# A change to a kernel

A Trainium2 kernel in Tile for eight cores. Each change is traced through the code before it is run; then its result is given, and at the end why.

## The inputs

From the reference program:

~~~python
kernel_name = 'mk_conv_seq_d2_conv_nchw512_3912d8'
~~~

The reference program's inputs, by name, type and shape, before any split over the cores:

~~~text
x: bfloat16 [8, 512, 32, 32]
L0_conv_Wq: bfloat16 [512, 512]
L0_conv_bq: bfloat16 [512]
L0_conv_Wk: bfloat16 [512, 512]
L0_conv_bk: bfloat16 [512]
L0_conv_Wv: bfloat16 [512, 512]
L0_conv_bv: bfloat16 [512]
L0_conv_Wo: bfloat16 [512, 512]
L0_conv_bo: bfloat16 [512]
L0_conv_Wsp: bfloat16 [8, 512]
L0_conv_bsp: bfloat16 [8]
L0_conv_Wse1: bfloat16 [32, 512]
L0_conv_bse1: bfloat16 [32]
L0_conv_Wse2: bfloat16 [512, 32]
L0_conv_bse2: bfloat16 [512]
L0_conv_gamma: bfloat16 [512]
L0_conv_beta: bfloat16 [512]
L1_conv_PE: bfloat16 [32, 32, 32]
L1_conv_Wq: bfloat16 [256, 512]
L1_conv_bq: bfloat16 [256]
L1_conv_Wk: bfloat16 [256, 512]
L1_conv_bk: bfloat16 [256]
L1_conv_Wv: bfloat16 [512, 512]
L1_conv_bv: bfloat16 [512]
L1_conv_W1: bfloat16 [512, 512]
L1_conv_b1: bfloat16 [512]
L1_conv_W2: bfloat16 [512, 512]
L1_conv_b2: bfloat16 [512]
~~~

## The kernel

This version passes the check below.

~~~python
import math
from contextlib import ExitStack
import ml_dtypes
import numpy as np
from concourse import mybir
from concourse.libnrt import PhysicalAddress, get_dma_mask_from_physical, logical_to_physical_core_id
BF = mybir.dt.bfloat16
F32 = mybir.dt.float32
AF = mybir.ActivationFunctionType
OP = mybir.AluOpType
AX = mybir.AxisListType
NT = 8
CT = 4
H = 8
def input_shard_spec():
    return {"x": (("core_a", "core_b", "hbm"), None, None, None)}
def _pool_tables():
    n = np.arange(1024)
    r, c = n // 32, n % 32
    pm = np.zeros((1024, 49), np.float32)
    up = np.zeros((49, 1024), np.float32)
    for i in range(7):
        r0, r1 = math.floor(i * 32 / 7), math.ceil((i + 1) * 32 / 7)
        for j in range(7):
            c0, c1 = math.floor(j * 32 / 7), math.ceil((j + 1) * 32 / 7)
            pm[(r >= r0) & (r < r1) & (c >= c0) & (c < c1), i * 7 + j] = 1.0
    cell = (r * 7 // 32) * 7 + (c * 7 // 32)
    up[cell, n] = 1.0
    return pm, up
SCALE0 = 0.125
SCALE1 = 1.0 / math.sqrt(32.0)
def send_piece(tc, cc, sem, dst_ap, src_ap, first, stores):
    for arm in tc.SwitchCoreId([mybir.EngineType.Pool, mybir.EngineType.SP], n=256):
        rank = arm.logical % 8
        if rank == 0:
            if first:
                cc.wait_entry_barrier(synchronizes=[dst_ap(None)])
            inc = 0
            for r in range(1, 8):
                src = logical_to_physical_core_id(arm.logical + r, arm.node_id_4, trn_type="TRN2")
                inc += bin(get_dma_mask_from_physical(src, arm.pa.phys)).count("1")
            cc.wait_inc(sem, inc, acquire=[dst_ap(None)])
            stores()
        else:
            dst = logical_to_physical_core_id(arm.logical - rank, arm.node_id_4, trn_type="TRN2")
            pa = PhysicalAddress.from_phys(dst, node_id=arm.node_id_4)
            cc.remote_dma(dst_ap(rank), src_ap, remote_sem=sem, pid=pa.pnc, routing_id=pa.rid,
                          dma_engine_mask=get_dma_mask_from_physical(arm.pa.phys, dst))
def kernel(tc, ins, outs):
    nc = tc.nc
    out = outs[0]
    pm_np, up_np = _pool_tables()
    pm_d = nc.inline_tensor(np.ascontiguousarray(pm_np.reshape(8, 128, 49).transpose(1, 0, 2)), name="pm_tab")
    up_d = nc.inline_tensor(up_np.astype(ml_dtypes.bfloat16), name="up_tab")
    id_d = nc.inline_tensor(np.eye(128).astype(ml_dtypes.bfloat16), name="id_tab")
    hm_np = np.zeros((128, 2), np.float32)
    for i in range(2):
        hm_np[(np.arange(128) % 64) // 32 == i, i] = 1.0
    hmask_d = nc.inline_tensor(hm_np, name="hmask_tab")
    def mm(*a, **k):
        return tc.keep_in_program_order(nc.tensor.matmul(*a, **k))
    def trn(*a):
        return tc.keep_in_program_order(nc.tensor.transpose(*a))
    with ExitStack() as es:
        cp = es.enter_context(tc.sbuf_pool(name="const", bufs=1))
        ep = es.enter_context(tc.sbuf_pool(name="epool", bufs=14))
        sp = es.enter_context(tc.sbuf_pool(name="small", bufs=2))
        ps_av = es.enter_context(tc.psum_pool(name="ps_av", bufs=1))
        ps0 = ExitStack()
        ps_s = ps0.enter_context(tc.psum_pool(name="ps_s0", bufs=2))
        ps_pj = ps0.enter_context(tc.psum_pool(name="ps_pj", bufs=2))
        def slot(dt=F32):
            return ps_s.tile([128, 2, 512] if dt == F32 else [128, 4, 512], dt, tag="s", name="s")
        def bank(dt=F32):
            if ps_pj is None:
                return slot(dt)
            return ps_pj.tile([128, 1, 512] if dt == F32 else [128, 2, 512], dt, tag="pj", name="pj")
        xs = cp.tile([128, CT, 1024], BF, name="xs", tag="tx")
        xin = ins["x"].rearrange("b (t p) h w -> p (b t) (h w)", p=128)
        for t in range(CT):
            (nc.sync if t % 2 == 0 else nc.scalar).dma_start(out=xs[:, t, :], in_=xin[:, t, :])
        wse1 = cp.tile([32, 512], BF, name="wse1")
        nc.sync.dma_start(out=wse1[:], in_=ins["L0_conv_Wse1"][:, :])
        ident = cp.tile([128, 128], BF, name="ident")
        nc.scalar.dma_start(out=ident[:], in_=id_d[:, :])
        wse2 = cp.tile([128, CT, 32], BF, name="wse2")
        nc.scalar.dma_start(out=wse2[:], in_=ins["L0_conv_Wse2"].rearrange("(t p) j -> p t j", p=128))
        wT = {}
        for nm in ["L0_conv_Wq", "L0_conv_Wk", "L0_conv_Wv", "L0_conv_Wo", "L1_conv_Wq", "L1_conv_Wk",
                   "L1_conv_Wv", "L1_conv_W1", "L1_conv_W2"]:
            ro = ins[nm].shape[0]
            w = cp.tile([128, CT, ro], BF, name="wT_" + nm, tag="tw_" + nm)
            nc.sync.dma_start_transpose(out=w[:, :, :], in_=ins[nm][:, :])
            wT[nm] = w
        col = {}
        vcols = {}
        def load_vecs(tag, vecs):
            n = sum(k for _, k in vecs)
            vrow = cp.tile([n, 128], BF, name="vrow" + tag)
            o = 0
            for name, k in vecs:
                if k == 2:
                    for c in range(2):
                        for d in range(2):
                            nc.gpsimd.dma_start(out=vrow[o:o + 2, d * 64 + c * 32:d * 64 + c * 32 + 32],
                                                in_=ins[name].rearrange("(k c d e) -> c d k e", k=2, c=2, d=2)[c, d])
                else:
                    nc.gpsimd.dma_start(out=vrow[o:o + k, :], in_=ins[name].rearrange("(k p) -> k p", p=128))
                col[name] = (tag, o)
                o += k
            return vrow
        def turn_vecs(tag, vrow):
            n = vrow.shape[0]
            p = bank(BF)
            trn(p[:, 0, 0:n], vrow[:, :], ident[0:n, 0:n])
            vcols[tag] = cp.tile([128, n], F32, name="vcol" + tag)
            nc.vector.tensor_copy(vcols[tag][:], p[:, 0, 0:n])
        def vc(name, t, k=1):
            tag, o = col[name]
            return vcols[tag][:, o + t:o + t + k]
        vrow_a = load_vecs("a", [("L0_conv_bse2", 4), ("L0_conv_bq", 4), ("L0_conv_bk", 4)])
        bse1 = cp.tile([32, 1], BF, name="bse1")
        nc.gpsimd.dma_start(out=bse1[:], in_=ins["L0_conv_bse1"].rearrange("(p f) -> p f", f=1))
        wsp = cp.tile([8, 512], BF, name="wsp")
        nc.gpsimd.dma_start(out=wsp[:], in_=ins["L0_conv_Wsp"][:, :])
        rows = cp.tile([1, 512 * 2 + 8], BF, name="rows")
        nc.gpsimd.dma_start(out=rows[:, 1024:1032], in_=ins["L0_conv_bsp"].rearrange("(o f) -> o f", o=1))
        pm = cp.tile([128, NT, 49], F32, name="pm", tag="toT")
        nc.gpsimd.dma_start(out=pm[:], in_=pm_d[:, :, :])
        up = cp.tile([49, 1024], BF, name="up")
        nc.gpsimd.dma_start(out=up[:], in_=up_d[:, :])
        vrow_b = load_vecs("b", [("L0_conv_bv", 4), ("L0_conv_gamma", 4), ("L0_conv_beta", 4), ("L1_conv_b1", 4),
                                 ("L1_conv_b2", 4), ("L1_conv_bq", 2), ("L1_conv_bk", 2)])
        for i, nm in enumerate(["L0_conv_bo", "L1_conv_bv"]):
            nc.gpsimd.dma_start(out=rows[:, 512 * i:512 * (i + 1)], in_=ins[nm].rearrange("(o f) -> o f", o=1))
        hmask = cp.tile([128, 2], F32, name="hmask")
        nc.gpsimd.dma_start(out=hmask[:], in_=hmask_d[:, :])
        k1 = cp.tile([128, 2, 1024], BF, name="k1")
        for t in range(2):
            for j in range(4):
                nc.gpsimd.dma_start(out=k1[32 * j:32 * j + 32, t, :], in_=ins["L1_conv_PE"].rearrange("d h w -> d (h w)"))
        ones = cp.tile([1, 128], BF, name="ones")
        nc.vector.memset(ones[:], 1.0)
        e8 = cp.tile([1, 128], BF, name="e8")
        nc.vector.memset(e8[:], 0.0)
        nc.vector.memset(e8[:, 8:9], 1.0)
        xpow = cp.tile([128, 1], F32, name="xpow")
        nc.vector.memset(xpow[:], -0.5)
        mrow = cp.tile([128, 1024], BF, name="mrow")
        mv = cp.tile([128, CT, 128], BF, name="mv")
        psum_x = cp.tile([128, CT], F32, name="psum_x")
        xf = cp.tile([128, CT, 1024], BF, name="xf", tag="txf")
        for t in range(CT):
            nc.vector.tensor_scalar(xf[:, t, :], xs[:, t, :], 1.0, 0.0, OP.mult, OP.add, accum_out=psum_x[:, t:t + 1])
        w_ps = slot(BF)
        for t in range(CT):
            trn(w_ps[:, 0, t * 32:(t + 1) * 32], wse1[:, t * 128:(t + 1) * 128], ident[0:32, 0:32])
        for t in range(CT):
            trn(w_ps[0:32, 2, t * 128:(t + 1) * 128], wse2[:, t, :], ident[:, :])
        wse1T = cp.tile([128, CT, 32], BF, name="wse1T")
        nc.scalar.copy(wse1T[:], w_ps[:, 0, 0:128].rearrange("p (t k) -> p t k", t=CT))
        wse2T = cp.tile([32, 512], BF, name="wse2T")
        nc.scalar.copy(wse2T[:], w_ps[0:32, 2, :])
        turn_vecs("a", vrow_a)
        w3_ps = slot(BF)
        for t in range(CT):
            trn(w3_ps[:, 0, t * 8:t * 8 + 8], wsp[:, t * 128:(t + 1) * 128], ident[0:8, 0:8])
        wspT = cp.tile([128, CT, 8], BF, name="wspT")
        nc.scalar.copy(wspT[:], w3_ps[:, 0, 0:32].rearrange("p (t k) -> p t k", t=CT))
        pooled = cp.tile([128, CT], BF, name="pooled")
        nc.vector.tensor_scalar(pooled[:], psum_x[:], 1.0 / 1024, None, OP.mult)
        h_ps = slot()
        for t in range(CT):
            mm(h_ps[0:32, 0, 0:1], wse1T[:, t, :], pooled[:, t:t + 1], start=t == 0, stop=t == CT - 1)
        h1 = cp.tile([32, 1], BF, name="h1")
        nc.vector.tensor_scalar(h1[:], h_ps[0:32, 0, 0:1], bse1[:], 0.0, OP.add, OP.max)
        for t in range(CT):
            mm(h_ps[:, 1, t:t + 1], wse2T[:, t * 128:(t + 1) * 128], h1[:], start=True, stop=True)
        cw = cp.tile([128, CT], F32, name="cw")
        nc.vector.tensor_tensor(cw[:], h_ps[:, 1, 0:CT], vc("L0_conv_bse2", 0, 4), OP.add)
        nc.scalar.activation(cw[:], cw[:], AF.Tanh, scale=0.5)
        nc.vector.tensor_scalar(cw[:], cw[:], 0.5, 0.5, OP.mult, OP.add)
        for t in (0, 3, 1, 2):
            if t == 3:
                nc.scalar.activation(xf[:, t, :], xs[:, t, :], AF.Copy, scale=cw[:, t:t + 1])
            else:
                nc.vector.tensor_scalar(xf[:, t, :], xs[:, t, :], cw[:, t:t + 1], None, OP.mult)
        sp_ps = slot()
        for n in range(NT):
            for t in range(CT):
                mm(sp_ps[:, 0, n * 8:n * 8 + 8], xs[:, t, n * 128:(n + 1) * 128], wspT[:, t, :],
                   start=(n == 0 and t == 0), stop=False, skip_group_check=True)
        for n in range(NT):
            mm(sp_ps[:, 0, n * 8:n * 8 + 8], ones[:, 0:128], rows[:, 1024:1032], start=False, stop=True, skip_group_check=True)
        th = cp.tile([128, 64], F32, name="th")
        nc.scalar.activation(th[:], sp_ps[:, 0, 0:64], AF.Tanh, scale=0.5)
        mgb = cp.tile([49, 8], BF, name="mgb")
        mtok = cp.tile([128, NT, H], F32, name="mtok")
        minv = cp.tile([128, NT, H], F32, name="minv")
        def mask_cells():
            p = bank()
            for n in range(NT):
                mm(p[0:49, 0, 0:8], pm[:, n, :], th[:, n * 8:n * 8 + 8], start=n == 0, stop=n == NT - 1)
            nc.vector.tensor_scalar(mgb[:], p[0:49, 0, 0:8], 0.0, None, OP.is_gt)
        def mask_tokens():
            p = bank()
            for n in range(NT):
                mm(p[:, 0, n * 8:n * 8 + 8], up[:, n * 128:(n + 1) * 128], mgb[:], start=True, stop=True)
            nc.vector.tensor_copy(mtok[:], p[:, 0, 0:64].rearrange("p (n h) -> p n h", n=NT))
            nc.vector.tensor_copy(v0[:, :, :, 64:65], mtok[:].unsqueeze(3))
            nc.vector.tensor_scalar(minv[:], mtok[:], -1.0, 1.0, OP.mult, OP.add)
        def mask_rows():
            nc.vector.memset(mrow[:], 1.0)
            for c in range(2):
                p = bank()
                mm(p[0:8, 0, :], mgb[:], up[:, c * 512:(c + 1) * 512], start=True, stop=True)
                nc.vector.tensor_scalar(mrow[0:8, c * 512:(c + 1) * 512], p[0:8, 0, :], -1.0, 1.0, OP.mult, OP.add)
        qk0 = cp.tile([128, 2, CT, 1024], BF, name="qk0", tag="tqk0")
        q0, k0 = qk0[:, 0], qk0[:, 1]
        v01 = cp.tile([128, NT * H * 65 + NT * 512], BF, name="v01", tag="tv01")
        v0 = v01[:, 0:NT * H * 65].rearrange("p (m h d) -> p m h d", m=NT, h=H)
        v1 = v01[:, NT * H * 65:].rearrange("p (m c) -> p m c", m=NT)
        est = cp.tile([128, 16, 2, 512], BF, name="est", tag="tbig")
        X1 = cp.tile([128, CT, 1024], BF, name="X1")
        qz = cp.tile([128, 2, 2, 1024], BF, name="qz")
        oT = cp.tile([128, CT, 1024], BF, name="oT", tag="toT")
        u9 = cp.tile([128, 512], BF, name="u9")
        bvb = cp.tile([128, 512], BF, name="bvb")
        wqk1 = {}
        denall = cp.tile([128, 2, CT, 2, 4], F32, name="denall")
        sum0 = cp.tile([128, CT, 4, 2, 2], F32, name="sum0")
        sum1 = cp.tile([128, CT, 4, 2], F32, name="sum1")
        def hsl(a):
            return slice(a * 512, (a + 1) * 512)
        def proj0(p, b, dst, w, bn, t, c, act=False):
            for ct in range(CT):
                mm(p[:, b, :], wT[w][:, ct, t * 128:(t + 1) * 128], xf[:, ct, hsl(c)], start=ct == 0, stop=ct == CT - 1)
            yield
            if act:
                nc.scalar.activation(dst[:, t, hsl(c)], p[:, b, :], AF.Identity, bias=vc(bn, t))
            else:
                nc.vector.tensor_scalar(dst[:, t, hsl(c)], p[:, b, :], vc(bn, t), None, OP.add)
        def q_0(p, b, t, c, act=False):
            return proj0(p, b, q0, "L0_conv_Wq", "L0_conv_bq", t, c, act)
        def k_0(p, b, t, c, act=False):
            return proj0(p, b, k0, "L0_conv_Wk", "L0_conv_bk", t, c, act)
        def v_0(p, b, m):
            for ct in range(CT):
                mm(p[:, b, :], xf[:, ct, m * 128:(m + 1) * 128], wT["L0_conv_Wv"][:, ct, :], start=ct == 0, stop=ct == CT - 1)
            yield
            mb = mtok[:, m, :].unsqueeze(2).to_broadcast([128, H, 64])
            nc.vector.tensor_tensor(v0[:, m, :, 0:64], p[:, b, :].rearrange("p (h d) -> p h d", h=H), mb, OP.mult)
            vdone.add(m)
        vdone = set()
        def mean_rows(p, b):
            xmean = cp.tile([128, CT], BF, name="xmean")
            nc.vector.tensor_tensor(xmean[:], pooled[:], cw[:], OP.mult)
            for t in range(CT):
                for ct in range(CT):
                    mm(p[:, b, t:t + 1], wT["L0_conv_Wv"][:, ct, t * 128:(t + 1) * 128], xmean[:, ct:ct + 1],
                       start=ct == 0, stop=ct == CT - 1)
            yield
            nc.vector.memset(mv[:], 0.0)
            for t in range(CT):
                for j in range(2):
                    nc.vector.tensor_copy(mv[64 * j:64 * j + 64, t, 2 * t + j:2 * t + j + 1], p[64 * j:64 * j + 64, b, t:t + 1])
                nc.vector.tensor_copy(mv[:, t, 8:9], vc("L0_conv_bv", t))
        def u_rows(p, b):
            for ct in range(CT):
                mm(p[:, b, :], mv[:, ct, :], wT["L0_conv_Wo"][:, ct, :], start=ct == 0, stop=False)
            mm(p[:, b, :], e8[:], rows[:, 0:512], start=False, stop=True)
            yield
            nc.vector.tensor_copy(u9[:], p[:, b, :])
        def bv_rows(p, b):
            mm(p[:, b, :], ones[:, 0:128], rows[:, 512:1024], start=True, stop=True)
            yield
            nc.vector.tensor_copy(bvb[:], p[:, b, :])
        def prep_l1():
            for nm in ("L1_conv_Wq", "L1_conv_Wk"):
                w = cp.tile([128, CT, 256], BF, name="wp_" + nm)
                src = wT[nm][:].rearrange("p t (k c d e) -> p t k c d e", k=2, c=2, d=2)
                dst = w[:].rearrange("p t (k d c e) -> p t k d c e", k=2, c=2, d=2)
                for t in range(CT):
                    for k in range(2):
                        for c in range(2):
                            nc.gpsimd.tensor_copy(dst[:, t, k, :, c, :], src[:, t, k, c, :, :])
                wqk1[nm] = w
            for t in range(2):
                for i in range(2):
                    nc.vector.tensor_scalar(qz[:, t, i, :], k1[:, t, :], vc("L1_conv_bq", t), hmask[:, i:i + 1], OP.add, OP.mult)
                nc.vector.tensor_scalar(k1[:, t, :], k1[:, t, :], vc("L1_conv_bk", t), None, OP.add)
        at = {}
        atT = {}
        yn = {}
        def half_tiles(a):
            at[a] = cp.tile([128, 4, 512], BF, name=f"at{a}", tag="tat")
            atT[a] = cp.tile([128, CT, 512], BF, name=f"atT{a}", tag=f"tatT{a}")
            yn[a] = cp.tile([128, 4, 512], BF, name=f"yn{a}", tag="tyn")
        def s_0(u):
            a, t, m = u
            s = slot()
            ms = slice(m * 128, (m + 1) * 128)
            for j in range(2):
                mm(s[:, j, :], k0[64 * j:64 * j + 64, t, ms], q0[64 * j:64 * j + 64, t, hsl(a)], start=True, stop=True)
            e = ep.tile([128, 2, 512], BF, tag="e", name="e")
            nc.scalar.activation(e[:], s[:], AF.Exp, scale=SCALE0)
            return e
        def av_0(a, t, m, e, av):
            for n in range(4):
                for j in range(2):
                    mm(av[:, j, n * 65:n * 65 + 65], e[:, j, n * 128:(n + 1) * 128], v0[:, m, 2 * t + j, :],
                       start=(m == 0 and n == 0), stop=m == NT - 1, skip_group_check=True)
        def fin_0(a, t, av):
            avv = av[:, :, 0:260].rearrange("p b (n d) -> p b n d", n=4)
            den = denall[:, a, t]
            mi = minv[:, 4 * a:4 * a + 4, 2 * t:2 * t + 2].rearrange("p n h -> p h n")
            mk = mtok[:, 4 * a:4 * a + 4, 2 * t:2 * t + 2].rearrange("p n h -> p h n")
            nc.vector.tensor_tensor(den, avv[:, :, :, 64], mi, OP.add)
            r = sp.tile([128, 2, 4], F32, tag="r", name="r")
            nc.vector.reciprocal(r[:], den)
            nc.vector.tensor_tensor(r[:], r[:], mk, OP.mult)
            nc.vector.tensor_tensor(
                at[a][:, :, t * 128:(t + 1) * 128].rearrange("p n (h d) -> p h n d", h=2), avv[:, :, :, 0:64],
                r[:].unsqueeze(3).to_broadcast([128, 2, 4, 64]), OP.mult)
        def tr_at(p, b, a, t):
            for n in range(4):
                trn(p[:, b, n * 128:(n + 1) * 128], at[a][:, n, t * 128:(t + 1) * 128], ident[:])
            yield
            nc.vector.tensor_copy(atT[a][:, t, :], p[:, b, :])
        def wo_ln(p, b, a, n):
            ns = slice((4 * a + n) * 128, (4 * a + n + 1) * 128)
            y = p[:, b, :]
            mm(y, mrow[:, ns], u9[:], start=True, stop=False, skip_group_check=True)
            for ct in range(CT):
                mm(y[:, ct * 128:(ct + 1) * 128], xf[:, ct, ns], ident[:], start=False, stop=False, skip_group_check=True)
            for ct in range(CT):
                mm(y, atT[a][:, ct, n * 128:(n + 1) * 128], wT["L0_conv_Wo"][:, ct, :], start=False, stop=ct == CT - 1, skip_group_check=True)
            yield
            st = sp.tile([128, 6], F32, tag="st", name="st")
            nc.vector.bn_stats(st[:], y)
            mvv = sp.tile([128, 2], F32, tag="mvv", name="mvv")
            nc.vector.bn_aggr(mvv[:], st[:])
            rs = sp.tile([128, 1], F32, tag="rs", name="rs")
            nc.vector.tensor_scalar(rs[:], mvv[:, 1:2], 1e-5, None, OP.add)
            nc.gpsimd.tensor_tensor(rs[:], rs[:], xpow[:], OP.pow)
            nc.vector.tensor_scalar(yn[a][:, n, :], y, mvv[:, 0:1], rs[:], OP.subtract, OP.mult)
        def tr_x1(p, b, a, ct):
            for n in range(4):
                trn(p[:, b, n * 128:(n + 1) * 128], yn[a][:, n, ct * 128:(ct + 1) * 128], ident[:])
            yield
            nc.vector.tensor_scalar(X1[:, ct, hsl(a)], p[:, b, :], vc("L0_conv_gamma", ct), vc("L0_conv_beta", ct), OP.mult, OP.add)
        def proj1(p, b, nm, t, c):
            for ct in range(CT):
                mm(p[:, b, :], wqk1[nm][:, ct, t * 128:(t + 1) * 128], X1[:, ct, hsl(c)], start=ct == 0, stop=ct == CT - 1)
        def q_1(p, b, t, c):
            proj1(p, b, "L1_conv_Wq", t, c)
            yield
            for i in range(2):
                qd = qz[:, t, i, hsl(c)]
                nc.vector.scalar_tensor_tensor(qd, p[:, b, :], hmask[:, i:i + 1], qd, OP.mult, OP.add)
        def k_1(p, b, t, c):
            proj1(p, b, "L1_conv_Wk", t, c)
            yield
            nc.vector.tensor_tensor(k1[:, t, hsl(c)], p[:, b, :], k1[:, t, hsl(c)], OP.add)
        def v_1(p, b, m):
            for ct in range(CT):
                mm(p[:, b, :], X1[:, ct, m * 128:(m + 1) * 128], wT["L1_conv_Wv"][:, ct, :], start=ct == 0, stop=ct == CT - 1)
            yield
            nc.vector.tensor_tensor(v1[:, m, :], p[:, b, :], bvb[:], OP.add)
        def s_1pair(hp, m, c, e):
            t, i = divmod(hp, 2)
            s = slot()
            ms = slice(m * 128, (m + 1) * 128)
            for j in range(2):
                mm(s[:, j, :], k1[64 * j:64 * j + 64, t, ms], qz[64 * j:64 * j + 64, t, i, hsl(c)], start=True, stop=True)
            nc.scalar.activation(e, s[:], AF.Exp, scale=SCALE1)
        def sums(hp, m, e, part):
            for j in range(2):
                jk = sp.tile([128, 512], BF, tag="jk", name="jk", bufs=1)
                nc.vector.tensor_scalar(jk[:], e[:, j, :], 1.0, 0.0, OP.mult, OP.add, accum_out=sum0[:, hp, m, j, part:part + 1])
        def s_1full(hp, m):
            t, i = divmod(hp, 2)
            ms = slice(m * 128, (m + 1) * 128)
            s = [slot(), slot()]
            for c in range(2):
                for j in range(2):
                    mm(s[j][:, c, :], k1[64 * j:64 * j + 64, t, ms], qz[64 * j:64 * j + 64, t, i, hsl(c)], start=True, stop=True)
            es_ = []
            for j in range(2):
                e = ep.tile([128, 2, 512], BF, tag="e", name="e")
                nc.scalar.activation(e[:], s[j][:], AF.Exp, scale=SCALE1, accum_out=sum1[:, hp, m - 4, j:j + 1])
                es_.append(e)
            return es_
        vn = {}
        def vscale0(hp):
            sm = sp.tile([128, 4, 2], F32, tag="sm", name="sm")
            nc.vector.tensor_tensor(sm[:], sum0[:, hp, :, :, 0], sum0[:, hp, :, :, 1], OP.add)
            nc.vector.reciprocal(sm[:], sm[:])
            w = cp.tile([128, 8, 2, 64], BF, tag="tw_L1_conv_W" + "qk"[hp % 2], name="vn")
            nc.vector.tensor_tensor(w[:, 0:4], v1[:, 0:4, hp * 128:(hp + 1) * 128].rearrange("p m (h d) -> p m h d", h=2),
                                    sm[:].unsqueeze(3).to_broadcast([128, 4, 2, 64]), OP.mult)
            vn[hp] = w
        def vscale1(hp, m):
            sm = sp.tile([128, 2], F32, tag="sm1", name="sm1")
            nc.vector.reciprocal(sm[:], sum1[:, hp, m - 4, :])
            nc.vector.tensor_tensor(vn[hp][:, m], v1[:, m, hp * 128:(hp + 1) * 128].rearrange("p (h d) -> p h d", h=2),
                                    sm[:].unsqueeze(2).to_broadcast([128, 2, 64]), OP.mult)
        def av_1(hp, m, ea, eb, av):
            for c in range(2):
                for j, e in enumerate((ea[c], eb[c])):
                    mm(av[64 * j:64 * j + 64, c, :], vn[hp][:, m, j, :], e, start=m == 0, stop=m == NT - 1)
        def fin_1(hp, c, av, act):
            (nc.scalar.copy if act else nc.vector.tensor_copy)(oT[:, hp, hsl(c)], av[:, c, :])
        def chunk(*work, dt=F32):
            if ps_pj is not None and (dt == F32 or len(work) > 2):
                per = 1 if dt == F32 else 2
                for i in range(0, len(work), per):
                    p = bank(dt)
                    parts = [f(p, b, *args) for b, (f, *args) in enumerate(work[i:i + per])]
                    for g in parts:
                        next(g)
                    for g in parts:
                        next(g, None)
                return
            p = bank(dt)
            parts = [f(p, b, *args) for b, (f, *args) in enumerate(work)]
            for g in parts:
                next(g)
            for g in parts:
                next(g, None)
        half_tiles(0)
        L0U = [(a, t, m) for a in range(2) for t in range(CT) for m in range(NT)]
        bg = {
            0: [lambda: chunk((v_0, 0), (v_0, 1))],
            1: [lambda: chunk((k_0, 1, 0), (k_0, 1, 1))],
            2: [lambda: chunk((q_0, 1, 0), (v_0, 2))],
            3: [lambda: chunk((v_0, 3), (v_0, 4))],
            4: [lambda: chunk((v_0, 5), (k_0, 2, 0))],
            5: [lambda: chunk((v_0, 6), (k_0, 2, 1))],
            6: [lambda: chunk((v_0, 7), (q_0, 2, 0))],
            8: [lambda: turn_vecs("b", vrow_b), lambda: chunk((k_0, 3, 0),)],
            9: [lambda: chunk((k_0, 3, 1),), prep_l1],
            10: [lambda: chunk((q_0, 3, 0),)],
            11: [mask_rows, lambda: chunk((mean_rows,),)],
            12: [lambda: chunk((q_0, 0, 1),)],
            13: [lambda: chunk((u_rows,), (bv_rows,))],
            14: [lambda: chunk((q_0, 1, 1),), lambda: chunk((tr_at, 0, 0), (tr_at, 0, 1), dt=BF)],
            16: [lambda: half_tiles(1), lambda: chunk((q_0, 2, 1),)],
            17: [lambda: chunk((tr_at, 0, 2), (tr_at, 0, 3), dt=BF)],
            18: [lambda: chunk((wo_ln, 0, 0), (wo_ln, 0, 1))],
            19: [lambda: chunk((wo_ln, 0, 2), (wo_ln, 0, 3))],
            20: [lambda: chunk((q_0, 3, 1),)],
            21: [lambda: chunk(*[(tr_x1, 0, ct) for ct in range(CT)], dt=BF)],
            23: [lambda: chunk((k_1, 0, 0), (q_1, 0, 0))],
            25: [lambda: chunk((k_1, 1, 0), (q_1, 1, 0))],
            27: [lambda: chunk((v_1, 0), (v_1, 1))],
            28: [lambda: chunk((tr_at, 1, 0), (tr_at, 1, 1), dt=BF)],
            29: [lambda: chunk((v_1, 2), (v_1, 3))],
            33: [lambda: chunk((tr_at, 1, 2), (tr_at, 1, 3), dt=BF)],
            34: [lambda: chunk((wo_ln, 1, 0), (wo_ln, 1, 1))],
            35: [lambda: chunk((wo_ln, 1, 2), (wo_ln, 1, 3))],
            37: [lambda: chunk(*[(tr_x1, 1, ct) for ct in range(CT)], dt=BF)],
            38: [lambda: chunk((q_1, 0, 1), (q_1, 1, 1))],
            39: [lambda: chunk((k_1, 0, 1),)],
            41: [lambda: chunk((v_1, 4), (v_1, 5))],
            43: [lambda: chunk((v_1, 6), (v_1, 7))],
            46: [lambda: chunk((k_1, 1, 1),)],
        }
        def pump(i):
            for f in bg.pop(i, ()):
                f()
        pend = []
        cur = {}
        def do_av0(limit, keep):
            n = 0
            while pend and n < limit and len(pend) > keep and pend[0][2] in vdone:
                a, t, m, e = pend.pop(0)
                if m == 0:
                    if n:
                        pump(ses)
                    cur["av"] = ps_av.tile([128, 2, 512], F32, tag="av", name="av")
                av_0(a, t, m, e, cur["av"])
                if m == NT - 1:
                    fin_0(a, t, cur["av"])
                n += 1
        ses = 0
        chunk((q_0, 0, 0), (k_0, 0, 0, True))
        for s_i in range(32):
            for u in L0U[2 * s_i:2 * s_i + 2]:
                pend.append((*u, s_0(u)))
            if s_i == 0:
                mask_cells()
                chunk((k_0, 0, 1, True),)
                mask_tokens()
            do_av0(3, 2)
            pump(ses)
            ses += 1
        ps0.close()
        ps_s = es.enter_context(tc.psum_pool(name="ps_s1", bufs=3))
        ps_pj = None
        for s_i in range(8):
            for k in range(2):
                hp, m = divmod(2 * s_i + k, 4)
                s_1pair(hp, m, 0, est[:, hp * 4 + m])
            do_av0(2, 0)
            pump(ses)
            if s_i >= 4:
                sums(0, s_i - 4, est[:, s_i - 4], 0)
            ses += 1
        assert not pend
        eb = {}
        for hp in range(CT):
            for s_i in range(2):
                for m in (2 * s_i, 2 * s_i + 1):
                    e = ep.tile([128, 2, 512], BF, tag="e", name="e")
                    s_1pair(hp, m, 1, e[:])
                    eb[hp, m] = e
                    sums(hp, m, e, 1)
                if hp:
                    for m in ((5, 6), (7,))[s_i]:
                        ea, ebb = eb[hp - 1, m]
                        av_1(hp - 1, m, (ea[:, 0, :], ea[:, 1, :]), (ebb[:, 0, :], ebb[:, 1, :]), cur["av"])
                    if s_i == 1:
                        for c in range(2):
                            fin_1(hp - 1, c, cur["av"], False)
                pump(ses)
                ses += 1
            vscale0(hp)
            for m in range(4, 8):
                eb[hp, m] = s_1full(hp, m)
                vscale1(hp, m)
                if hp < CT - 1:
                    sums(hp + 1, m - 4, est[:, hp * 4 + m], 0)
                if m == 4:
                    cur["av"] = ps_av.tile([128, 2, 512], F32, tag="av", name="av")
                for mm_ in ({4: (), 5: (0, 1), 6: (2, 3, 4), 7: (5,)} if hp == CT - 1 else {4: (), 5: (), 6: (0, 1), 7: (2, 3, 4)})[m]:
                    if mm_ < 4:
                        a0, a1 = est[:, hp * 4 + mm_], eb[hp, mm_]
                        av_1(hp, mm_, (a0[:, 0, :], a1[:, 0, :]), (a0[:, 1, :], a1[:, 1, :]), cur["av"])
                    else:
                        ea, ebb = eb[hp, mm_]
                        av_1(hp, mm_, (ea[:, 0, :], ea[:, 1, :]), (ebb[:, 0, :], ebb[:, 1, :]), cur["av"])
                pump(ses)
                ses += 1
        mj = sp.tile([1, 1], F32, tag="mj", name="mj")
        tc.keep_in_program_order(nc.scalar.activation(mj[:], xpow[0:1, :], AF.Mish))
        for m in (6, 7):
            ea, ebb = eb[CT - 1, m]
            av_1(CT - 1, m, (ea[:, 0, :], ea[:, 1, :]), (ebb[:, 0, :], ebb[:, 1, :]), cur["av"])
        assert not bg, bg
        for c in range(2):
            fin_1(CT - 1, c, cur["av"], c == 1)
        hm = cp.tile([128, CT, 1024], BF, name="hm", tag="tx")
        fin = cp.tile([128, 4, CT, 256], BF, name="fin", tag="txf")
        big = cp.tile([128, 2, 7, CT, 256], BF, name="recv01", tag="tbig")
        r2 = cp.tile([128, 7, CT, 256], BF, name="recv2", tag="tqk0")
        r3 = cp.tile([128, 7, CT, 256], BF, name="recv3", tag="tv01")
        recv = [big[:, 0], big[:, 1], r2[:], r3[:]]
        with tc.collective(replica_groups=[list(range(8))], shared_outs=[big[:], r2[:], r3[:]], sems=4) as cc:
            def quarter(w, src, qt, evac):
                p = slot()
                qs = slice(qt * 256, (qt + 1) * 256)
                for oc in range(CT):
                    for ct in range(CT):
                        mm(p[:, oc // 2, (oc % 2) * 256:(oc % 2) * 256 + 256], wT[w][:, ct, oc * 128:(oc + 1) * 128], src[:, ct, qs],
                           start=ct == 0, stop=ct == CT - 1)
                for oc in range(CT):
                    evac(oc, qs, p[:, oc // 2, (oc % 2) * 256:(oc % 2) * 256 + 256])
            def w1(qt):
                quarter("L1_conv_W1", oT, qt, lambda oc, qs, po: nc.scalar.activation(
                    hm[:, oc, qs], po, AF.Mish, bias=vc("L1_conv_b1", oc)))
            def w2(qt):
                quarter("L1_conv_W2", hm, qt, lambda oc, qs, po: nc.vector.scalar_tensor_tensor(
                    fin[:, qt, oc, :], po, vc("L1_conv_b2", oc), X1[:, oc, qs], OP.add, OP.add))
            w1(0)
            for qt in range(4):
                qs = slice(qt * 256, (qt + 1) * 256)
                if qt < 3:
                    w1(qt + 1)
                w2(qt)
                def stores(qt=qt, qs=qs):
                    for r in range(8):
                        nc.sync.dma_start(
                            out=out[r].rearrange("(t p) h w -> p t (h w)", p=128)[:, :, qs],
                            in_=fin[:, qt] if r == 0 else recv[qt][:, r - 1])
                send_piece(tc, cc, cc.sems[qt],
                           lambda rank, qt=qt: recv[qt] if rank is None else recv[qt][:, rank - 1].rearrange("p t n -> p (t n)"),
                           fin[:, qt].rearrange("p t n -> p (t n)"), qt == 0, stores)
~~~

## The check

Each version is built for the chip and then run in the instruction-level simulator with its race detector on. The run must end, and the outputs must be finite and agree with the reference within bounds. A version can fail by a data race, a semaphore race, a deadlock, NaN or inf, wrong values, a read of memory that it has not written, or a refusal by the build. The simulator fills memory that was never written with NaN and refuses most reads of bytes that still belong to an earlier tile. Tile gives a tile its slot at its first write; tiles of one tag take their slots in the order in which the code first writes them, while other ready work may be reordered; a deadlock over slots is found when the kernel is built.

## Change 1, to the kernel above

~~~diff
--- before.py
+++ after.py
@@ -75,6 +75,10 @@
             if ps_pj is None:
                 return slot(dt)
             return ps_pj.tile([128, 1, 512] if dt == F32 else [128, 2, 512], dt, tag="pj", name="pj")
+        def warm(n, src):
+            p = slot()
+            for _ in range(n):
+                mm(p[:, 0, :], src[:, 0:128], src, start=True, stop=True)
         xs = cp.tile([128, CT, 1024], BF, name="xs", tag="tx")
         xin = ins["x"].rearrange("b (t p) h w -> p (b t) (h w)", p=128)
         for t in range(CT):
@@ -152,6 +156,7 @@
         xf = cp.tile([128, CT, 1024], BF, name="xf", tag="txf")
         for t in range(CT):
             nc.vector.tensor_scalar(xf[:, t, :], xs[:, t, :], 1.0, 0.0, OP.mult, OP.add, accum_out=psum_x[:, t:t + 1])
+        warm(7, xs[:, 0, 0:512])
         w_ps = slot(BF)
         for t in range(CT):
             trn(w_ps[:, 0, t * 32:(t + 1) * 32], wse1[:, t * 128:(t + 1) * 128], ident[0:32, 0:32])
@@ -167,6 +172,7 @@
             trn(w3_ps[:, 0, t * 8:t * 8 + 8], wsp[:, t * 128:(t + 1) * 128], ident[0:8, 0:8])
         wspT = cp.tile([128, CT, 8], BF, name="wspT")
         nc.scalar.copy(wspT[:], w3_ps[:, 0, 0:32].rearrange("p (t k) -> p t k", t=CT))
+        warm(5, xs[:, 2, 0:512])
         pooled = cp.tile([128, CT], BF, name="pooled")
         nc.vector.tensor_scalar(pooled[:], psum_x[:], 1.0 / 1024, None, OP.mult)
         h_ps = slot()
@@ -430,41 +436,52 @@
                 next(g, None)
         half_tiles(0)
         L0U = [(a, t, m) for a in range(2) for t in range(CT) for m in range(NT)]
+        def work(*w, dt=F32):
+            return lambda: chunk(*w, dt=dt)
         bg = {
-            0: [lambda: chunk((v_0, 0), (v_0, 1))],
-            1: [lambda: chunk((k_0, 1, 0), (k_0, 1, 1))],
-            2: [lambda: chunk((q_0, 1, 0), (v_0, 2))],
-            3: [lambda: chunk((v_0, 3), (v_0, 4))],
-            4: [lambda: chunk((v_0, 5), (k_0, 2, 0))],
-            5: [lambda: chunk((v_0, 6), (k_0, 2, 1))],
-            6: [lambda: chunk((v_0, 7), (q_0, 2, 0))],
-            8: [lambda: turn_vecs("b", vrow_b), lambda: chunk((k_0, 3, 0),)],
-            9: [lambda: chunk((k_0, 3, 1),), prep_l1],
-            10: [lambda: chunk((q_0, 3, 0),)],
-            11: [mask_rows, lambda: chunk((mean_rows,),)],
-            12: [lambda: chunk((q_0, 0, 1),)],
-            13: [lambda: chunk((u_rows,), (bv_rows,))],
-            14: [lambda: chunk((q_0, 1, 1),), lambda: chunk((tr_at, 0, 0), (tr_at, 0, 1), dt=BF)],
-            16: [lambda: half_tiles(1), lambda: chunk((q_0, 2, 1),)],
-            17: [lambda: chunk((tr_at, 0, 2), (tr_at, 0, 3), dt=BF)],
-            18: [lambda: chunk((wo_ln, 0, 0), (wo_ln, 0, 1))],
-            19: [lambda: chunk((wo_ln, 0, 2), (wo_ln, 0, 3))],
-            20: [lambda: chunk((q_0, 3, 1),)],
-            21: [lambda: chunk(*[(tr_x1, 0, ct) for ct in range(CT)], dt=BF)],
-            23: [lambda: chunk((k_1, 0, 0), (q_1, 0, 0))],
-            25: [lambda: chunk((k_1, 1, 0), (q_1, 1, 0))],
-            27: [lambda: chunk((v_1, 0), (v_1, 1))],
-            28: [lambda: chunk((tr_at, 1, 0), (tr_at, 1, 1), dt=BF)],
-            29: [lambda: chunk((v_1, 2), (v_1, 3))],
-            33: [lambda: chunk((tr_at, 1, 2), (tr_at, 1, 3), dt=BF)],
-            34: [lambda: chunk((wo_ln, 1, 0), (wo_ln, 1, 1))],
-            35: [lambda: chunk((wo_ln, 1, 2), (wo_ln, 1, 3))],
-            37: [lambda: chunk(*[(tr_x1, 1, ct) for ct in range(CT)], dt=BF)],
-            38: [lambda: chunk((q_1, 0, 1), (q_1, 1, 1))],
-            39: [lambda: chunk((k_1, 0, 1),)],
-            41: [lambda: chunk((v_1, 4), (v_1, 5))],
-            43: [lambda: chunk((v_1, 6), (v_1, 7))],
-            46: [lambda: chunk((k_1, 1, 1),)],
+            0: [work((v_0, 0), (v_0, 1))],
+            1: [work((k_0, 1, 0), (k_0, 1, 1))],
+            2: [work((q_0, 1, 0), (v_0, 2))],
+            3: [work((v_0, 3), (v_0, 4))],
+            4: [work((v_0, 5),)],
+            5: [work((v_0, 6),)],
+            6: [work((v_0, 7), (k_0, 2, 0))],
+            7: [work((k_0, 2, 1),)],
+            8: [work((q_0, 2, 0),), lambda: turn_vecs("b", vrow_b)],
+            9: [work((k_0, 3, 0),), prep_l1],
+            10: [work((k_0, 3, 1),)],
+            11: [work((q_0, 3, 0),)],
+            12: [mask_rows, work((tr_at, 0, 0), (tr_at, 0, 1), dt=BF)],
+            13: [work((q_0, 0, 1),)],
+            14: [work((mean_rows,),), work((bv_rows,),)],
+            15: [work((u_rows,),)],
+            16: [lambda: half_tiles(1), work((q_0, 1, 1),)],
+            17: [work((tr_at, 0, 2), (tr_at, 0, 3), dt=BF)],
+            18: [work((wo_ln, 0, 0),)],
+            19: [work((wo_ln, 0, 1),)],
+            20: [work((wo_ln, 0, 2),)],
+            21: [work((wo_ln, 0, 3),)],
+            22: [work((q_0, 2, 1),)],
+            23: [work(*[(tr_x1, 0, ct) for ct in range(CT)], dt=BF)],
+            24: [work((k_1, 0, 0),)],
+            25: [work((q_1, 0, 0),)],
+            26: [work((q_0, 3, 1),)],
+            27: [work((k_1, 1, 0),)],
+            28: [work((q_1, 1, 0),)],
+            29: [work((tr_at, 1, 0), (tr_at, 1, 1), dt=BF), work((v_1, 0),)],
+            30: [work((tr_at, 1, 2), dt=BF), work((v_1, 1),)],
+            31: [work((v_1, 2),)],
+            33: [work((tr_at, 1, 3), dt=BF)],
+            34: [work((wo_ln, 1, 0), (wo_ln, 1, 1))],
+            35: [work((wo_ln, 1, 2), (wo_ln, 1, 3))],
+            36: [work((v_1, 3),)],
+            37: [work(*[(tr_x1, 1, ct) for ct in range(CT)], dt=BF)],
+            38: [work((q_1, 0, 1),)],
+            39: [work((k_1, 0, 1),)],
+            40: [work((v_1, 4), (v_1, 5))],
+            42: [work((v_1, 6), (v_1, 7))],
+            43: [work((q_1, 1, 1),)],
+            45: [work((k_1, 1, 1),)],
         }
         def pump(i):
             for f in bg.pop(i, ()):
@@ -504,8 +521,9 @@
                 s_1pair(hp, m, 0, est[:, hp * 4 + m])
             do_av0(2, 0)
             pump(ses)
-            if s_i >= 4:
-                sums(0, s_i - 4, est[:, s_i - 4], 0)
+            if s_i >= 6:
+                for m in (2 * s_i - 12, 2 * s_i - 11):
+                    sums(0, m, est[:, m], 0)
             ses += 1
         assert not pend
         eb = {}
@@ -556,33 +574,41 @@
         r2 = cp.tile([128, 7, CT, 256], BF, name="recv2", tag="tqk0")
         r3 = cp.tile([128, 7, CT, 256], BF, name="recv3", tag="tv01")
         recv = [big[:, 0], big[:, 1], r2[:], r3[:]]
-        with tc.collective(replica_groups=[list(range(8))], shared_outs=[big[:], r2[:], r3[:]], sems=4) as cc:
-            def quarter(w, src, qt, evac):
+        with tc.collective(replica_groups=[list(range(8))], shared_outs=[big[:], r2[:], r3[:]], sems=6) as cc:
+            def quarter(w, src, qt, ocs, evac):
                 p = slot()
                 qs = slice(qt * 256, (qt + 1) * 256)
-                for oc in range(CT):
+                for i, oc in enumerate(ocs):
                     for ct in range(CT):
-                        mm(p[:, oc // 2, (oc % 2) * 256:(oc % 2) * 256 + 256], wT[w][:, ct, oc * 128:(oc + 1) * 128], src[:, ct, qs],
+                        mm(p[:, i // 2, (i % 2) * 256:(i % 2) * 256 + 256], wT[w][:, ct, oc * 128:(oc + 1) * 128], src[:, ct, qs],
                            start=ct == 0, stop=ct == CT - 1)
-                for oc in range(CT):
-                    evac(oc, qs, p[:, oc // 2, (oc % 2) * 256:(oc % 2) * 256 + 256])
+                for i, oc in enumerate(ocs):
+                    evac(oc, qs, p[:, i // 2, (i % 2) * 256:(i % 2) * 256 + 256])
             def w1(qt):
-                quarter("L1_conv_W1", oT, qt, lambda oc, qs, po: nc.scalar.activation(
+                quarter("L1_conv_W1", oT, qt, range(CT), lambda oc, qs, po: nc.scalar.activation(
                     hm[:, oc, qs], po, AF.Mish, bias=vc("L1_conv_b1", oc)))
-            def w2(qt):
-                quarter("L1_conv_W2", hm, qt, lambda oc, qs, po: nc.vector.scalar_tensor_tensor(
+            npiece = [0]
+            def w2(qt, ocs=range(CT)):
+                quarter("L1_conv_W2", hm, qt, ocs, lambda oc, qs, po: nc.vector.scalar_tensor_tensor(
                     fin[:, qt, oc, :], po, vc("L1_conv_b2", oc), X1[:, oc, qs], OP.add, OP.add))
-            w1(0)
-            for qt in range(4):
                 qs = slice(qt * 256, (qt + 1) * 256)
-                if qt < 3:
-                    w1(qt + 1)
-                w2(qt)
-                def stores(qt=qt, qs=qs):
+                os_ = slice(ocs[0], ocs[-1] + 1)
+                def stores():
                     for r in range(8):
                         nc.sync.dma_start(
-                            out=out[r].rearrange("(t p) h w -> p t (h w)", p=128)[:, :, qs],
-                            in_=fin[:, qt] if r == 0 else recv[qt][:, r - 1])
-                send_piece(tc, cc, cc.sems[qt],
-                           lambda rank, qt=qt: recv[qt] if rank is None else recv[qt][:, rank - 1].rearrange("p t n -> p (t n)"),
-                           fin[:, qt].rearrange("p t n -> p (t n)"), qt == 0, stores)
+                            out=out[r].rearrange("(t p) h w -> p t (h w)", p=128)[:, os_, qs],
+                            in_=fin[:, qt, os_] if r == 0 else recv[qt][:, r - 1, os_])
+                send_piece(tc, cc, cc.sems[npiece[0]],
+                           lambda rank: recv[qt][:, :, os_] if rank is None else recv[qt][:, rank - 1, os_].rearrange("p t n -> p (t n)"),
+                           fin[:, qt, os_].rearrange("p t n -> p (t n)"), npiece[0] == 0, stores)
+                npiece[0] += 1
+            w1(0)
+            w2(0, (0, 1))
+            w2(0, (2, 3))
+            w1(1)
+            w1(2)
+            w2(1)
+            w1(3)
+            w2(2)
+            w2(3, (0, 1))
+            w2(3, (2, 3))
~~~

### Trace

1. Hunks in order.
 - `warm(n, src)`: takes one `slot()` (tag "s", ps_s0, bufs=2), writes bank 0 of it, and nothing reads it.
 - `warm(7, xs[:, 0, 0:512])` goes before `w_ps`; `warm(5, xs[:, 2, 0:512])` goes after `wspT`.
 - `bg` is rewritten: the session of many projection, transpose, LayerNorm and mean chunks moves. It touches q0, k0, v0, mv, u9, bvb, atT, yn, X1, qz, k1, v1 and tag "pj".
 - `sums(0, ...)` moves from `s_i >= 4` to `s_i >= 6`, two tiles each.
 - The tail: `quarter` takes `ocs`, `w2` makes the stores and sends, there are six pieces, and `sems=6`.

2. `warm`. Each matmul has lhsT [128,128], rhs [128,512] and a 512-column fp32 output, which is one bank by the Trainium skill's PSUM page, with `start=True` each time. Is `xs` written first? The x loads stand earlier, t=0 and t=2 both. The slot is released after its last matmul, since no reader exists. Nothing here goes wrong.

3. Session bookkeeping for the new `bg`. In session `s_i` the code first runs `for u in L0U[2 * s_i:2 * s_i + 2]: pend.append((*u, s_0(u)))`, then `do_av0(3, 2)`, then `pump(ses)`, with `ses == s_i`. So an item under key i is issued after the score matmuls of session i. The one exception is the inner `pump(ses)` in `do_av0`, which also uses the current `ses`. `L0U` index is a*32 + t*8 + m, so head pair t of half 0 starts at session 4t, and of half 1 at 16 + 4t.

4. First trips of `do_av0`, by `vdone`.
 - Session 0 consumes 0 and pumps v 0,1. Session 1 consumes m=0,1. Session 2 consumes 0 and pumps v2.
 - Session 3 consumes m=2 and pumps v3,4. Session 4 consumes m=3,4 and pumps v5. Session 5 consumes m=5 and pumps v6. Session 6 consumes m=6, leaves 7 pending and pumps v7.
 - Session 7 holds 9 tiles, consumes m=7 with `fin_0(0,0)`, then meets (0,1,0) with n=1, so `pump(ses)` pops key 7, not key 8. Nine is below `bufs=14`, so the e tiles suffice.
 - Session 9 ends t=1, session 12 ends t=2 and session 16 ends t=3.

5. Who writes q0 and k0 before `s_0` reads them? `s_0` reads `k0[..., t, ms]` and `q0[64 * j:64 * j + 64, t, hsl(a)]`.
 - t=1, session 4: k_0 at 1, q_0 at 2. Covered.
 - t=2, session 8, units (0,2,0) and (0,2,1): `6: [work((v_0, 7), (k_0, 2, 0))]` and `7: [work((k_0, 2, 1),)]` supply k0. The q half is under `8: [work((q_0, 2, 0),), ...]`. That key is popped by the `pump(ses)` at the end of session 8, after both `s_0` calls of session 8 have been issued.

6. Could key 8 run sooner? In session 7 both pump calls use 7, and `ses += 1` follows. In session 8 the two `s_0` calls come before `do_av0`. So in code order the matmuls reading `q0[:, 2, 0:512]` precede the only write of that range, `dst[:, t, hsl(c)]` in `proj0` for (q_0, 2, 0). Before the change that chunk was under key 6.

7. Could scheduling save the order? Tile takes dependences from the access history in code order, so the later write is placed after the read as a WAR, not before it. The matmuls go through `tc.keep_in_program_order` as well. Is the range written by anyone else? `qk0` is the first tile of tag "tqk0"; `q_0` for t=0 and t=1 writes other t planes, k_0 writes `qk0[:, 1]`, and (q_0, 2, 1) at key 22 writes the other half. No memset of `qk0` exists. The tile already has its slot from (q_0, 0, 0), so the build has an address, but these bytes are unwritten: 128 partitions by 512 bf16. Four matmuls read them: two units, j=0 and 1.

8. Remaining q/k deadlines: t=3 at session 12 has k_0 at 9 and 10 and q_0 at 11. Half 1: session 16 has q at 13, 20 at 16, 24 at 22, 28 at 26. All arrive in time, so t=2 of half 0 is the sole late one.

9. Other `bg` consumers. tr_at (0,0),(0,1) at 12 follow session 9; (0,2),(0,3) at 17 follow 16; `at[1]`, made at 16, is first written at session 20. mean_rows 14, u_rows 15 and mask_rows 12 precede wo_ln at 18. The steady drain finishes half 1 at 20, 24, 28 and 32, and its tr_at sit at 29, 30 and 33. A single BF item goes through `bank(BF)`. Vector columns "b" turn at 8, before prep_l1 at 9. Layer 1: k_1/q_1 t=0 at 24/25 before 32; q_1 (0,1) at 38 before 40; k_1 (0,1) at 39 and v_1 4,5 at 40 before 42. Keys end at 45 of 64 sessions, so `assert not bg` holds.

10. `sums`: `est` 0..3 are written in the first two sessions of the second loop and summed at `s_i` 6 and 7. `vscale0(0)` comes later, so all four are filled.

11. Tail: w2 makes 2+1+1+2 = 6 pieces for 6 semaphores. Halves (0,1) and (2,3) use `i // 2` = 0, bank 0 only, and `os_` slices are contiguous along t. `npiece[0]` is read before its increment, and only piece 0 calls `cc.wait_entry_barrier`. No fault appears here.

12. Forecast: the run should meet, on every schedule, the session-8 read of `q0[:, 2, 0:512]` before anything has written it. The NaN that this would carry through Exp is a later effect of the same read, so the first failure is the unwritten read.

Verdict before the run: it reads memory that it has not written, or goes out of bounds (chance of passing: 3 in 100).

### Result

The version read memory that it had not written, or went out of bounds.

~~~text
concourse.bass_interp.WorkerFailure: Worker process crashed during simulation: 1 (exit code 1), 2 (exit code 1), 3 (exit code 1), 4 (exit code 1), 5 (exit code 1), 6 (exit code 1), 7 (exit code 1), 8 (exit code 1)
Worker 1 raised RuntimeError: Attempt to read data for sbuf tensor qk0_302 (id: 46) accessed memory that's uninitialized
(The other workers' errors are in this exception's `raised`, and on stderr.)
~~~

## Trying a fix

Steps 5 to 7 found it: worker 1's uninitialized tensor `qk0_302` is the tile `qk0`, and the bytes are `q0[:, 2, 0:512]`. A repair must issue `(q_0, 2, 0)` before session 8; key 7 does so and keeps the other placements. Step 8's recount finds no second late key.

~~~diff
--- before.py
+++ after.py
@@ -447,6 +447,6 @@
             5: [work((v_0, 6),)],
             6: [work((v_0, 7), (k_0, 2, 0))],
-            7: [work((k_0, 2, 1),)],
-            8: [work((q_0, 2, 0),), lambda: turn_vecs("b", vrow_b)],
+            7: [work((k_0, 2, 1), (q_0, 2, 0))],
+            8: [lambda: turn_vecs("b", vrow_b)],
             9: [work((k_0, 3, 0),), prep_l1],
             10: [work((k_0, 3, 1),)],
~~~

Key 7 is popped in session 7, so the write of `q0[:, 2, 0:512]` precedes both `s_0` calls of session 8. With fp32 work, `chunk` takes one "pj" tile per item and empties it before the next, so no PSUM is added. The main risk is a fault hidden so far in the six-piece tail, where the entry barrier now names only half of `recv[0]`. The counts there agree, so a pass is likely. Chance of passing: 86 in 100.

The patched version passed the check.

The run confirms that issuing `(q_0, 2, 0)` under key 7 is enough: the read now follows its write, and the fault is cured with no order added beyond that. The patched version was not run on a chip. It gives up a little of the change's spread, since session 7 now carries two projections and key 8 only the vector turn. Key 6 would serve too. The six-piece tail and the barrier on half of `recv[0]` passed only together with the rest, so neither is proven alone.

## Why change 1 failed

The first half of the rule comes from the check as described: bytes never written may not be read, here by plain matmuls; the other half is step 7's: a dependence tracker can only put a write that stands later in the code after the earlier read. Before the change, the chunk stood under key 6, two sessions ahead of its first reader.

A chip (not run) would take whatever SBUF held as the queries for those two key tiles, so the code itself makes the attention wrong, not only the checker unhappy.

The trace in hindsight. The forecast was right, by the right cause. Step 5 decided it, setting the session-8 `s_0` calls against the `pump(ses)` that ends the session; step 6 ruled out an earlier pop, and step 7 found no other writer. The result settles that the unwritten read is reported before any NaN. The failing run does not test the later keys; the patched version keeps them unchanged from key 9 on and passed, which bears out the deadlines of steps 8 and 9.

To carry over. When a table of background work is rescheduled, set each producer's session against the first session that reads its range, and count whether the pump runs before or after the reads inside that same session.
